# A change to a kernel

A Trainium2 kernel in Tile for eight cores. Each change is traced through the code before it is run; then its result is given, and at the end why.

## The inputs

From the reference program:

~~~python
kernel_name = 'mk_adaln_d1_jaxref_r8_bfe797'
~~~

The reference program's inputs, by name, type and shape, before any split over the cores:

~~~text
L0_attn_u: bfloat16 [2, 2048, 128]
L0_attn_in_proj_w: bfloat16 [642, 128]
L0_attn_conv_w: bfloat16 [384, 4]
L0_attn_conv_b: bfloat16 [384]
L0_attn_conv_w_bw: bfloat16 [384, 4]
L0_attn_conv_b_bw: bfloat16 [384]
L0_attn_dt_bias: bfloat16 [2]
L0_attn_dt_bias_bw: bfloat16 [2]
L0_attn_A_log: bfloat16 [2]
L0_attn_A_b_log: bfloat16 [2]
L0_attn_D: bfloat16 [2]
L0_attn_D_b: bfloat16 [2]
L0_attn_norm_w: bfloat16 [256]
L0_attn_out_proj_w: bfloat16 [128, 256]
L0_ffn_gate_w: bfloat16 [8, 128]
L0_ffn_gate_b: bfloat16 [8]
L0_ffn_expert_bias: bfloat16 [8]
L0_ffn_w1: bfloat16 [8, 128, 512]
L0_ffn_b1: bfloat16 [8, 512]
L0_ffn_w2: bfloat16 [8, 512, 128]
L0_ffn_b2: bfloat16 [8, 128]
L0_c: bfloat16 [2, 128]
L0_wmod: bfloat16 [128, 768]
~~~

## The kernel

This version passes the check below. Parts that the changes do not touch are left out, as marked.

~~~python
import numpy as np
import ml_dtypes
import concourse.bass as bass
from concourse import mybir
from concourse.libnrt import PhysicalAddress, get_dma_mask_from_physical, logical_to_physical_core_id
BF = mybir.dt.bfloat16
F16 = mybir.dt.float16
F32 = mybir.dt.float32
I32 = mybir.dt.int32
ALU = mybir.AluOpType
ACT = mybir.ActivationFunctionType
AX = mybir.AxisListType
def input_shard_spec():
    return {"L0_c": ("core_a", None)}
def _tables():
    i = np.arange(128)
    mf = (i[:, None] > i[None, :]).astype(np.float32)
    mb = (i[:, None] < i[None, :]).astype(np.float32)
    trif = i[:, None] <= i[None, :]
    trib = i[:, None] >= i[None, :]
    bf = np.concatenate([np.eye(128), mf, mb, np.ones((128, 128)), trif, trib], 1)
    core = np.zeros((8, 128, 32), np.float32)
# ... lines 23 to 46 left out
    rt = np.concatenate([np.tile(rt[None], (128, 1)), -i[:, None]], 1).astype(np.float32)
    k = np.arange(1408)
    iota = np.where(k < 1024, (k // 128 - 4) * 512 + k % 128, k)
    iota = np.tile(iota[None], (128, 1)).astype(np.float16)
    return bf.astype(ml_dtypes.bfloat16), core, rt, iota
def kernel(tc, ins, outs):
    nc = tc.nc
    out = outs[0]
    V, S, P, T = nc.vector, nc.scalar, nc.gpsimd, nc.tensor
# ... lines 56 to 63 left out
    def pool_after(start, earlier):
        for one in nc.cur_bb.bb.instructions[start:]:
            if one.engine == mybir.EngineType.Pool:
                tc.add_manual_dep(one, earlier.ins.name, dep, reason="order")
    def behind_pool(later, names):
        for name in names:
            tc.add_manual_dep(later.ins, name, dep, reason="order")
    def pool_names(start):
        return [one.name for one in nc.cur_bb.bb.instructions[start:] if one.engine == mybir.EngineType.Pool]
    def after(later, earlier):
        tc.add_manual_dep(later.ins, earlier.ins.name, dep, reason="order")
# ... lines 75 to 77 left out
    ) as psw, tc.psum_pool(name="psp", bufs=1) as psp, tc.psum_pool(name="psq", bufs=1) as psq:
        def work(name, shape=(128, 512), dt=F32):
            return psw.tile(list(shape), dt, name=name, tag="w")
        def pbank(name, shape=(128, 512), dt=F32):
            return psp.tile(list(shape), dt, name=name, tag="p")
        def qbank(name, shape=(128, 512), dt=F32):
            return psq.tile(list(shape), dt, name=name, tag="q")
        ring = [0]
        def late(name, shape=(128, 512), dt=F32):
            ring[0] += 1
            return (work, pbank, work, qbank)[ring[0] % 4](name, shape, dt)
        def ybank(name, shape=(128, 512), dt=F32):
            return psy.tile(list(shape), dt, name=name, tag="y")
        def act(out, in_, func, **kw):
            return S.activation(out=out, in_=in_, func=func, **kw)
        def rsqrt(dst, src, scale, bias):
            act(dst, src, ACT.Ln, scale=scale, bias=bias)
            return act(dst, dst, ACT.Exp, scale=-0.5)
        S.preload_act_table_set("natural_log_exp_and_others")
        x_sb = sb.tile([128, 4, 128], BF, name="x_sb")
        halo = sb.tile([128, 128], BF, name="halo")
        zer = sb.tile([128, 512], BF, name="zer")
        sel0 = sb.tile([128, 128], BF, name="sel0")
        cbpad = sb.tile([128, 2, 384], BF, name="cbpad")
        b2pad = sb.tile([128, 128], BF, name="b2pad")
        gwpad = sb.tile([128, 128], BF, name="gwpad")
        b1pad = sb.tile([128, 512], BF, name="b1pad")
        epsb = sb.tile([128, 1], F32, name="epsb")
# ... lines 106 to 114 left out
        w_in = sb.tile([128, 5, 128], BF, name="w_in")
        cst = sb.tile([128, 768], BF, name="cst")
        cw = sb.tile([128, 2, 384, 4], BF, name="cw")
        w_dt = sb.tile([2, 128], BF, name="w_dt")
        cT = sb.tile([128, 1], BF, name="cT")
        wmod = sb.tile([128, 768], BF, name="wmod")
        core = sb.tile([128, 32], F32, name="core")
        rt = sb.tile([128, 103], F32, name="rt")
        iota = sb.tile([128, 1408], F16, name="iota")
        hv = sb.tile([128, 3, 2, 2], BF, name="hv")
        nw = sb.tile([128, 2], BF, name="nw")
        w_out = sb.tile([128, 256], BF, name="w_out")
        gb8 = sb.tile([128, 2, 8], BF, name="gb8")
        w1 = sb.tile([128, 8, 512], BF, name="w1")
        w2 = sb.tile([128, 8, 4, 128], BF, name="w2")
# ... lines 130 to 134 left out
        def ld_hv(eng, k, d):
            eng.dma_start(out=hv[:, k, d, :], in_=ins[hvn[k][d]][:].unsqueeze(0).to_broadcast([128, 2]))
        A, Q = nc.scalar, nc.sync
# ... lines 138 to 160 left out
        Q.dma_start(out=rt[:], in_=d_rt[:, :])
        Q.dma_start(out=gb8[:, 0], in_=ins["L0_ffn_gate_b"][:].unsqueeze(0).to_broadcast([128, 8]))
        Q.dma_start(out=gb8[:, 1], in_=ins["L0_ffn_expert_bias"][:].unsqueeze(0).to_broadcast([128, 8]))
        Q.dma_start(out=b1pad[0:8, :], in_=ins["L0_ffn_b1"][:, :])
        Q.dma_start(out=b2pad[0:8, :], in_=ins["L0_ffn_b2"][:, :])
        Q.dma_start(out=iota[:], in_=d_iota[:, :])
        def load_experts(t, gate, order=None):
            g = P.tensor_copy(out=(w2[:, 0:8:4, 0, 0] if t == 2 else w1[:, 0:8:4, 0]), in_=gate)
            if order is not None:
                behind_pool(g, order)
            for e in range(0, 8, 4):
                if t == 2:
                    src = ins["L0_ffn_w2"][e : e + 4, :, :].rearrange("e (f j) m -> f e j m", j=4)
                    Q.dma_start(out=w2[:, e : e + 4], in_=src)
                else:
                    Q.dma_start(out=w1[:, e : e + 4, :], in_=ins["L0_ffn_w1"][e : e + 4, :, :].rearrange("e d f -> d e f"))
        ident, mf, mb, ones = (cst[:, 128 * k : 128 * k + 128] for k in range(4))
        tri = [cst[:, 512:640], cst[:, 640:768]]
        mstrict = [mf, mb]
        pwarm = ybank("pwarm")
        def keep_warm(n, prev=None, bank=None):
            for _ in range(n):
                m = T.matmul(pwarm[:] if bank is None else bank, zer[:, 0:128], zer[:], start=True, stop=True)
                if prev is not None:
                    after(m, prev)
                if bank is not None:
                    prev = m
            return m
# ... lines 189 to 192 left out
        wT = sb.tile([128, 642], BF, name="wT")
        pw = [work("pw0", (128, 512), BF), work("pw1", (128, 130), BF)]
        wTv = wT[:, 0:640].rearrange("d (p g) -> d g p", g=5)
        for g in range(4):
            T.transpose(pw[0][:, 128 * g : 128 * g + 128], w_in[:, g, :], ident)
        tp = T.transpose(pw[1][:, 0:128], w_in[:, 4, :], ident)
        wte = [
            act(wTv[:, 0:4, :], pw[0][:].rearrange("d (g p) -> d g p", g=4), ACT.Copy),
            act(wTv[:, 4, :], pw[1][:, 0:128], ACT.Copy),
        ]
        st = sb.tile([128, 5, 6], F32, name="st")
        mv = sb.tile([128, 5, 2], F32, name="mv")
        rs = sb.tile([128, 5], F32, name="rs")
        nm = sb.tile([128, 5], F32, name="nm")
# ... lines 207 to 213 left out
        ce = sb.tile([128, 2], F32, name="ce")
        act(ce[:, 0:1], cT[:], ACT.Exp, scale=-1.0)
        V.tensor_scalar(out=ce[:, 0:1], in0=ce[:, 0:1], scalar1=1.0, scalar2=None, op0=ALU.add)
        V.reciprocal(out=ce[:, 1:2], in_=ce[:, 0:1])
        sc = sb.tile([128, 1], BF, name="sc")
        sc0 = V.tensor_tensor(out=sc[:], in0=cT[:], in1=ce[:, 1:2], op=ALU.mult)
        after(V.bn_stats(out=st[:, 4, :], in_=halo[:]), sc0)
        V.bn_aggr(out=mv[:, 4, :], in_=st[:, 4, :])
        rsqrt(rs[:, 4:5], mv[:, 4, 1:2], 1.0, epsb[:])
        pm = work("pm", (128, 6))
        for j in range(6):
            pml = T.matmul(pm[:, j : j + 1], wmod[:, 128 * j : 128 * j + 128], sc[:], start=True, stop=True)
        keep_warm(3, tp)
        keep_warm(4, pml)
        xT = sb.tile([128, 512], BF, name="xT")
        pxt = ybank("pxt", (128, 512), BF)
        for c in range(4):
            after(T.transpose(pxt[:, 128 * c : 128 * c + 128], x_sb[:, c, :], ident), tp)
        mod = sb.tile([128, 6], F32, name="mod")
        V.tensor_copy(out=mod[:], in_=pm[:])
        modi = V.tensor_scalar(out=mod[:, 1:5:3], in0=mod[:, 1:5:3], scalar1=1.0, scalar2=None, op0=ALU.add)
        mm2 = sb.tile([128, 2, 2], F32, name="mm2")
        hn = sb.tile([128, 5, 128], BF, name="hn")
        ph = work("ph", (128, 512), BF)
        ph2 = qbank("ph2", (128, 64), BF)
        hT = sb.tile([128, 520], BF, name="hT")
        nms = []
# ... lines 241 to 251 left out
        for c in range(4):
            T.transpose(ph[:, 128 * c : 128 * c + 128], hn[:, c, :], ident)
        tp = T.transpose(ph2[:], hn[0:64, 4, :], ident[0:64, 0:64])
        keep_warm(3, tp)
        T.transpose(pw[1][:, 128:130], w_dt[:], ident[0:2, 0:2])
        hv4 = hT[:, 3:515].rearrange("d (j c) -> d c j", c=4)
        pv4 = ph[:].rearrange("d (c j) -> d c j", c=4)
        V.tensor_scalar(
            out=hv4[:, 0:2], in0=pv4[:, 0:2], scalar1=mod[:, 1:2], scalar2=mod[:, 0:1], op0=ALU.mult, op1=ALU.add
        )
        hte = act(hv4[:, 2:4], pv4[:, 2:4], ACT.Identity, scale=mod[:, 1:2], bias=mod[:, 0:1])
        after(act(xT[:], pxt[:], ACT.Copy), hte)
        for k in range(2):
            V.tensor_scalar(out=mm2[:, k, :], in0=mod[:, 0:2], scalar1=core[:, k : k + 1], scalar2=None, op0=ALU.mult)
            V.tensor_scalar(
                out=hT[:, 0:3] if k == 0 else hT[:, 515:518],
                in0=ph2[:, 32 * k : 32 * k + 3],
                scalar1=mm2[:, k, 1:2],
# ... lines 270 to 272 left out
            )
        after(act(wT[:, 640:642], pw[1][:, 128:130], ACT.Copy), hte)
        wc = sb.tile([128, 2, 4, 384], BF, name="wc")
        for d in range(2):
            for k in range(4):
                wci = (P if d == 1 else V).tensor_tensor(
                    out=wc[:, d, k, :], in0=wT[:, 256:640], in1=cw[:, d, :, k], op=ALU.mult
                )
                if d == 0:
                    after(wci, (hni, modi, modi, modi)[k])
        pdt = pbank("pdt", (128, 16))
        pdt3 = pdt[:].rearrange("p (c k) -> p c k", c=4)
        for c in range(4):
            T.matmul(pdt3[:, c, 0:2], hT[:, 3 + 128 * c : 131 + 128 * c], wT[:, 640:642], start=True, stop=True)
        x16 = sb.tile([128, 2, 2, 4], F32, name="x16")
        e16 = sb.tile([128, 16], F32, name="e16")
        u16 = sb.tile([128, 16], F32, name="u16")
        l16 = sb.tile([128, 16], F32, name="l16")
        dt = sb.tile([128, 2, 2, 4], F32, name="dt")
        av = sb.tile([128, 2, 2, 4], BF, name="av")
        af = sb.tile([128, 2, 2, 4], F32, name="af")
        aneg = sb.tile([128, 2, 2], F32, name="aneg")
# ... lines 295 to 302 left out
        V.scalar_tensor_tensor(out=e16[:], in0=xf, scalar=-1.0, in1=xf, op0=ALU.mult, op1=ALU.max)
        act(e16[:], e16[:], ACT.Exp, scale=-1.0)
        V.tensor_scalar(out=u16[:], in0=e16[:], scalar1=1.0, scalar2=None, op0=ALU.add)
        act(l16[:], u16[:], ACT.Ln)
        v16 = sb.tile([128, 16], F32, name="v16")
        V.tensor_scalar(out=v16[:], in0=u16[:], scalar1=-1.0, scalar2=1e-30, op0=ALU.add, op1=ALU.add)
        V.reciprocal(out=v16[:], in_=v16[:])
        V.tensor_tensor(out=v16[:], in0=v16[:], in1=e16[:], op=ALU.mult)
        V.scalar_tensor_tensor(out=l16[:], in0=l16[:], scalar=1e-30, in1=v16[:], op0=ALU.add, op1=ALU.mult)
        dtf = dt[:].rearrange("p d h i -> p (d h i)")
        V.scalar_tensor_tensor(out=dtf, in0=xf, scalar=0.0, in1=l16[:], op0=ALU.max, op1=ALU.add)
# ... lines 314 to 316 left out
        V.tensor_copy(out=af[:], in_=av[:])
        def off(d, k):
            return 3 + (k - 3 if d == 0 else 3 - k)
        xB = sb.tile([128, 2, 4, 320], BF, name="xB")
        pxx = {}
        pxB = [qbank("pxB0", (128, 4, 64)), work("pxB1", (128, 4, 64))]
        def conv_tok(d):
            first = {}
            for i in range(2):
                pxx[d, i] = ybank(f"px{d}{i}", (128, 2, 256))
            for k in range(5):
                for c in range(4):
                    px, pB = pxx[d, c // 2][:, c % 2, :], pxB[d][:, c, :]
                    if k < 4:
                        o = off(d, k) + 128 * c
                        lhs, rhs = hT[:, o : o + 128], wc[:, d, k]
                    else:
                        lhs, rhs = sel0[:], cbpad[:, d]
                    for t, dst, r in ((c // 2, px, rhs[:, 0:256]), (2, pB, rhs[:, 256:320])):
                        m = T.matmul(dst, lhs, r, start=(t not in first), stop=(k == 4), skip_group_check=True)
                        if t in first:
                            after(m, first[t])
                        else:
                            first[t] = m
        conv_tok(0)
        pxt_ = pbank("psx", (128, 64))
        psx = pxt_[:, 0:32].rearrange("p (d k h c) -> p d k h c", d=2, k=2, h=2)
        ptot = pxt_[:, 32:48].rearrange("p (k h c) -> p k h c", k=2, h=2)
        s0 = T.matmul(pxt_[:], ones, zer[:, 0:64], start=True, stop=False, skip_group_check=True)
        def acc(dst, lhs, rhs):
            after(T.matmul(dst, lhs, rhs, start=False, stop=False, skip_group_check=True), s0)
        for d in range(2):
            for kind in range(2):
# ... lines 350 to 362 left out
        bcbf = sb.tile([128, 2], F32, name="bcbf")
        wst = sb.tile([128, 2, 2, 2, 4], F32, name="wst")
        wsb = sb.tile([128, 2, 2, 2, 4], BF, name="wsb")
        dec = sb.tile([128, 2, 4], F32, name="dec")
        dmsg = sb.tile([128, 2], F32, name="dmsg")
# ... lines 368 to 370 left out
        V.tensor_copy(out=bcbf[:], in_=pxt_[:, 48:50])
# ... lines 372 to 377 left out
        dgath = sb.tile([128, 8, 2], F32, name="dgath")
# ... lines 379 to 383 left out
        gs = sb.tile([128, 4], F32, name="gs")
        mg = mod[:, 2:6:3]
        V.tensor_scalar(out=gs[:, 0:2], in0=mg, scalar1=0.0, scalar2=2.0, op0=ALU.is_ge, op1=ALU.mult)
        V.scalar_tensor_tensor(out=gs[:, 2:4], in0=mg, scalar=-1.0, in1=mg, op0=ALU.mult, op1=ALU.max)
        V.tensor_scalar(out=gs[:, 2:4], in0=gs[:, 2:4], scalar1=0.25, scalar2=None, op0=ALU.max)
        V.scalar_tensor_tensor(out=mg, in0=gs[:, 0:2], scalar=-1.0, in1=gs[:, 2:4], op0=ALU.add, op1=ALU.mult)
        pall = pbank("pall")
        pgw, pwg, pwo, pxg, pgb, pb1 = (pall[:, a:b] for a, b in ((0, 8), (8, 40), (40, 296), (296, 328), (328, 456), (456, 488)))
        p0 = T.matmul(pall[:], ones, zer[:], start=True, stop=False, skip_group_check=True)
        def add(dst, lhs, rhs):
            mm = T.matmul(dst, lhs, rhs, start=False, stop=False, skip_group_check=True)
            after(mm, p0)
            return mm
        wo = sb.tile([128, 256], BF, name="wo")
        V.tensor_scalar(out=wo[:], in0=w_out[:], scalar1=mod[:, 2:3], scalar2=None, op0=ALU.mult)
        nwf = sb.tile([128, 2], F32, name="nwf")
        V.tensor_copy(out=nwf[:], in_=nw[:])
        gwT = sb.tile([128, 8], F32, name="gwT")
        add(pgw, gwpad[:], ident[:, 0:8])
        for j in range(4):
            add(pb1[:, 8 * j : 8 * j + 8], b1pad[:, j:512:4], ident[:, 0:8])
        for h in range(2):
            add(pwo[:, 128 * h : 128 * h + 128], wo[:, 128 * h : 128 * h + 128], ident)
        V.tensor_copy(out=gwT[:], in_=pgw)
        g2 = sb.tile([128, 2, 8], F32, name="g2")
        V.tensor_scalar(out=g2[:, 0], in0=gwT[:], scalar1=mod[:, 4:5], scalar2=None, op0=ALU.mult)
        V.tensor_scalar(out=g2[:, 1], in0=gwT[:], scalar1=mod[:, 3:4], scalar2=None, op0=ALU.mult)
        ghl = sb.tile([128, 2, 2, 8], BF, name="ghl")
        def split(k):
            V.tensor_copy(out=ghl[:, 0, k], in_=g2[:, k])
            V.tensor_tensor(out=ghl[:, 1, k], in0=g2[:, k], in1=ghl[:, 0, k], op=ALU.subtract)
        split(slice(0, 2))
        for k in range(2):
            add(pwg[:, 16:32], ones, ghl[:, k].rearrange("p a e -> p (a e)"))
        woT = sb.tile([128, 2, 128], BF, name="woT")
        for h in range(2):
            V.tensor_scalar(
                out=woT[:, h, :], in0=pwo[:, 128 * h : 128 * h + 128], scalar1=nwf[:, h : h + 1], scalar2=None, op0=ALU.mult
            )
        b1T = sb.tile([128, 8, 4], BF, name="b1T")
        nb1 = sb.tile([128, 8, 4], BF, name="nb1")
        b1f = sb.tile([128, 8, 4], F32, name="b1f")
        V.tensor_copy(out=b1f[:], in_=pb1.rearrange("p (j e) -> p e j", j=4))
        V.tensor_copy(out=b1T[:], in_=b1f[:])
        V.tensor_scalar(out=nb1[:], in0=b1f[:], scalar1=-1.0, scalar2=None, op0=ALU.mult)
        V.scalar_tensor_tensor(out=g2[:, 0], in0=pwg[:, 16:24], scalar=-1.0 / 128.0, in1=g2[:, 0], op0=ALU.mult, op1=ALU.add)
        split(slice(0, 1))
        gdi = sb.tile([128, 2, 128], BF, name="gdi")
        gdf = sb.tile([128, 128], F32, name="gdf")
        P.tensor_scalar(out=gdf[:], in0=ident, scalar1=mod[:, 5:6], scalar2=None, op0=ALU.mult)
        P.tensor_copy(out=gdi[:, 0], in_=gdf[:])
        P.tensor_tensor(out=gdi[:, 1], in0=gdf[:], in1=gdi[:, 0], op=ALU.subtract)
        for k in range(2):
            add(pgb, ones, gdi[:, k, :])
        zs = sb.tile([128, 2, 512], BF, name="zs")
        pzs = [None, None]
        def zproj(h):
            pzs[h] = (ybank if h else work)(f"pz{h}")
            return T.matmul(pzs[h][:], wT[:, 128 * h : 128 * h + 128], hT[:, 3:515], start=True, stop=True)
        def zsilu(h):
            return act(zs[:, h, :], pzs[h][:], ACT.Silu)
        zproj(0)
        conv_tok(1)
        R = sb.tile([128, 2, 2, 4, 128], BF, name="R")
        for h in range(2):
            P.tensor_tensor(
                out=R[:, 1, h],
                in0=tri[1].unsqueeze(1).to_broadcast([128, 4, 128]),
                in1=av[:, 1, h, :].unsqueeze(2).to_broadcast([128, 4, 128]),
                op=ALU.mult,
            )
        for d, h in ((0, 0), (0, 1)):
            for c in range(4):
                V.tensor_scalar(out=R[:, d, h, c, :], in0=tri[d], scalar1=af[:, d, h, c : c + 1], scalar2=None, op0=ALU.mult)
        hvf = sb.tile([128, 4], F32, name="hvf")
        V.tensor_copy(out=hvf[:], in_=hv[:, 2].rearrange("p d h -> p (d h)"))
        DI = sb.tile([128, 4, 128], BF, name="DI")
        dii = P.tensor_tensor(
            out=DI[:],
            in0=ident.unsqueeze(1).to_broadcast([128, 4, 128]),
            in1=hvf[:].unsqueeze(2).to_broadcast([128, 4, 128]),
            op=ALU.mult,
        )
        g0p = nc.gpsimd.partition_id() // 4 * 4
        Dm = sb.tile([128, 4, 2], F32, name="Dm")
        P.tensor_scalar(out=Dm[:], in0=dgath[:, bass.ds(g0p, 4), :], scalar1=-1.0, scalar2=None, op0=ALU.add)
        F = sb.tile([128, 4, 4, 2], F32, name="F")
        P.tensor_tensor(
            out=F[:],
            in0=core[:, 8:24].rearrange("p (j k) -> p j k", j=4).unsqueeze(3).to_broadcast([128, 4, 4, 2]),
            in1=Dm[:].unsqueeze(1).to_broadcast([128, 4, 4, 2]),
            op=ALU.mult,
        )
        P.tensor_scalar(out=F[:], in0=F[:], scalar1=1.0, scalar2=None, op0=ALU.add)
        F2 = sb.tile([128, 4, 2, 2], F32, name="F2")
        P.tensor_tensor(out=F2[:], in0=F[:, :, 0:2, :], in1=F[:, :, 2:4, :], op=ALU.mult)
        cf = sb.tile([128, 4, 2], F32, name="cf")
        P.tensor_tensor(out=cf[:], in0=F2[:, :, 0, :], in1=F2[:, :, 1, :], op=ALU.mult)
        cfi = P.tensor_tensor(out=cf[:], in0=cf[:], in1=core[:, 2:6].unsqueeze(2).to_broadcast([128, 4, 2]), op=ALU.mult)
        dg = sb.tile([128, 4, 2, 128], BF, name="dg")
        dgi = P.tensor_tensor(
            out=dg[:].rearrange("p j h t -> p (j h) t"),
            in0=ident.unsqueeze(1).to_broadcast([128, 8, 128]),
            in1=cf[:].rearrange("p j h -> p (j h)").unsqueeze(2).to_broadcast([128, 8, 128]),
            op=ALU.mult,
        )
        Bw = sb.tile([128, 2, 2, 4, 2, 64], BF, name="Bw")
        def weigh(d, kind):
            return V.tensor_tensor(
                out=Bw[:, d, kind],
                in0=xB[:, d, :, 256:320].unsqueeze(2).to_broadcast([128, 4, 2, 64]),
                in1=wsb[:, d, kind].rearrange("p h c -> p c h").unsqueeze(3).to_broadcast([128, 4, 2, 64]),
                op=ALU.mult,
            )
        xd = sb.tile([128, 2, 4, 256], BF, name="xd")
        lsx = last6
        for d in range(2):
            for i in (0, 2, 1):
                if i == 2:
                    s = act(xB[:, d, :, 256:320], pxB[d][:], ACT.Silu)
                else:
                    s = act(xB[:, d, 2 * i : 2 * i + 2, 0:256], pxx[d, i][:], ACT.Silu)
                after(s, lsx)
                lsx = s
            bw1 = weigh(d, 1)
            if d == 0:
                s = zsilu(0)
                after(s, lsx)
                lsx = s
                for c in range(4):
                    for h in range(2):
                        hs = slice(128 * h, 128 * h + 128)
                        V.tensor_scalar(
                            out=xd[:, 0, c, hs], in0=xB[:, 0, c, hs], scalar1=dt[:, 0, h, c : c + 1], scalar2=None, op0=ALU.mult
                        )
        zproj(1)
        msg = sb.tile([128, 256], BF, name="msg")
        pmsg = qbank("pmsg", (128, 256))
        mfirst = {}
        for c in range(4):
            for h in range(2):
                for d in range(2):
                    m = T.matmul(
                        pmsg[64 * d : 64 * d + 64, 128 * h : 128 * h + 128],
                        Bw[:, d, 1, c, h, :],
                        xB[:, d, c, 128 * h : 128 * h + 128],
                        start=(c == 0 and h == 0),
                        stop=(c == 3),
                        skip_group_check=True,
                    )
                    if c == 0 and h == 0:
                        mfirst[d] = m
                    else:
                        after(m, mfirst[d])
        lastmsg = m
        msgi = V.tensor_copy(out=msg[:], in_=pmsg[:])
        gath = sb.tile([128, 8, 256], BF, name="gath")
        i0 = len(nc.cur_bb.bb.instructions)
        with tc.collective(replica_groups=allc, shared_outs=[gath[:]], sems=1) as cc:
            (recv,) = cc.sems
            inc = cc.remote_dma_broadcast_einops(gath[:], msg[:], remote_sem=recv, repeat="R p f -> S p R f")
            cc.wait_inc(recv, inc, acquire=[gath[:]])
        pool_after(i0, cfi)
        trigger = pool_names(i0)
        behind_pool(dgi, trigger)
        xdi = P.tensor_tensor(
            out=xd[:, 1].rearrange("p c (h t) -> p c h t", h=2),
            in0=xB[:, 1, :, 0:256].rearrange("p c (h t) -> p c h t", h=2),
            in1=dt[:, 1].rearrange("p h c -> p c h").unsqueeze(3).to_broadcast([128, 4, 2, 128]),
            op=ALU.mult,
        )
        behind_pool(xdi, trigger)
        BC = sb.tile([128, 2, 512], BF, name="BC")
        pbt, pct = work("pbt"), work("pct")
        for k in range(4):
            for d in range(2):
                T.matmul(
                    pct[64 * d : 64 * d + 64, :],
                    wc[:, d, k, 320:384],
                    hT[:, off(d, k) : off(d, k) + 512],
                    start=(k == 0),
                    stop=(k == 3),
                )
        for c in range(4):
            for d in range(2):
                T.matmul(
                    pbt[64 * d : 64 * d + 64, 128 * c : 128 * c + 128], xB[:, d, c, 256:320], ident, start=True, stop=True
                )
        s = zsilu(1)
        after(s, lsx)
        last_silu = act(BC[:, 1, :], pct[:], ACT.Silu, bias=bcbf[:, 1:2])
        after(last_silu, s)
        s = act(BC[:, 0, :], pbt[:], ACT.Copy)
        after(s, last_silu)
        last_silu = s
        pre = S.preload_act_table_set("natural_log_exp_and_others")
        after(pre, last_silu)
        WoG = sb.tile([128, 2, 8], BF, name="WoG")
        for h in range(2):
            for k in range(2):
                after(add(pwg[:, 8 * h : 8 * h + 8], wo[:, 128 * h : 128 * h + 128], ghl[:, k, 0, :]), m)
        for c in range(4):
            for k in range(2):
                after(add(pxg[:, 8 * c : 8 * c + 8], xT[:, 128 * c : 128 * c + 128], ghl[:, k, 0, :]), m)
        for h in range(2):
            wgi = V.tensor_scalar(
                out=WoG[:, h, :], in0=pwg[:, 8 * h : 8 * h + 8], scalar1=nwf[:, h : h + 1], scalar2=None, op0=ALU.mult
            )
            after(wgi, msgi)
        cst8 = sb.tile([128, 8], F32, name="cst8")
        V.tensor_tensor(out=cst8[:], in0=gb8[:, 0], in1=gb8[:, 1], op=ALU.add)
        V.tensor_tensor(out=cst8[:], in0=cst8[:], in1=pwg[:, 24:32], op=ALU.add)
        xg = sb.tile([128, 4, 8], F32, name="xg")
        xgi = V.tensor_copy(out=xg[:], in_=pxg.rearrange("p (c e) -> p c e", c=4))
        gbrow = sb.tile([128, 128], F32, name="gbrow")
        gbi = V.tensor_copy(out=gbrow[:], in_=pgb)
        after(xgi, msgi)
        after(gbi, msgi)
        chain = [None]
        def cm(*a, **k):
            m = T.matmul(*a, **k)
            after(m, lastmsg)
            if chain[0] is not None:
                after(m, chain[0])
            chain[0] = m
            return m
        Gm = sb.tile([128, 2, 512], BF, name="Gm")
        pgs = [qbank("pg0"), pbank("pg1")]
        E = sb.tile([128, 2, 2, 4, 128], BF, name="E")
        Ech = sb.tile([128, 2, 512], BF, name="Ech")
        Cch = sb.tile([128, 2, 512], BF, name="Cch")
        M = sb.tile([128, 2, 2, 4, 128], BF, name="M")
        Ms = {}
        def expE(d, h):
            pe = ybank("pe")
            cm(pe[:], mstrict[d], R[:, d, h].rearrange("p i t -> p (i t)"), start=True, stop=True)
            ea = act(E[:, d, h].rearrange("p i t -> p (i t)"), pe[:], ACT.Exp)
            after(ea, lastexp[0])
            lastexp[0] = ea
        def expM(d, h):
            Ms[d, h] = V.tensor_tensor(
                out=M[:, d, h].rearrange("p c t -> p (c t)"),
                in0=Gm[:, d],
                in1=E[:, d, h].rearrange("p c t -> p (c t)"),
                op=ALU.mult,
            )
        lastexp = [pre]
        def expC(h, bank):
            pc = bank("pc")
            for c in range(4):
                for d in range(2):
                    mm = cm(
                        pc[64 * d : 64 * d + 64, 128 * c : 128 * c + 128],
                        av[:, d, h, c : c + 1].to_broadcast([128, 64]),
                        tri[d],
                        start=(c == 0),
                        stop=(c == 3),
                        skip_group_check=True,
                    )
            ea = act(Ech[:, h, :], pc[:], ACT.Exp)
            after(ea, lastexp[0])
            lastexp[0] = ea
            V.tensor_tensor(out=Cch[:, h, :], in0=BC[:, 1, :], in1=Ech[:, h, :], op=ALU.mult)
        expE(0, 0)
        expE(0, 1)
        after(weigh(0, 0), bw1)
        after(weigh(1, 0), msgi)
        for d in range(2):
            for c in range(4):
                cm(
                    pgs[d][:, 128 * c : 128 * c + 128],
                    BC[64 * d : 64 * d + 64, 0, 128 * c : 128 * c + 128],
                    BC[64 * d : 64 * d + 64, 1, 128 * c : 128 * c + 128],
                    start=True,
                    stop=True,
                )
        for d in range(2):
            gmi = V.tensor_tensor(
                out=Gm[:, d].rearrange("p (c t) -> p c t", c=4),
                in0=pgs[d][:].rearrange("p (c t) -> p c t", c=4),
                in1=tri[d].unsqueeze(1).to_broadcast([128, 4, 128]),
                op=ALU.mult,
            )
            after(gmi, msgi)
        load_experts(1, Gm[:, 1, 0:2], [*trigger, xdi.ins.name])
        psts = []
        for h in range(2):
            pst = work("pst", (128, 384))
            psts.append(pst)
            for i in range(3):
                for d in range(2):
                    c = i if d == 0 else 3 - i
                    cm(
                        pst[64 * d : 64 * d + 64, 128 * i : 128 * i + 128],
                        Bw[:, d, 0, c, h, :],
                        xB[:, d, c, 128 * h : 128 * h + 128],
                        start=True,
                        stop=True,
                    )
        expE(1, 0)
        expC(0, qbank)
        expE(1, 1)
        expC(1, pbank)
        for d in range(2):
            for h in range(2):
                expM(d, h)
        H = sb.tile([128, 2, 4, 128], BF, name="H")
        phin = ybank("phin", (128, 2, 128))
        py = {(d, h): ybank(f"y{d}{h}") for d in range(2) for h in range(2)}
        def local(d, h):
            for c in range(4):
                xs = xB[:, d, c, 128 * h : 128 * h + 128]
                dst = py[d, h][:, 128 * c : 128 * c + 128]
                cm(dst, xs, DI[:, 2 * d + h, :], start=(c == 0), stop=False, skip_group_check=True)
                cm(dst, xd[:, d, c, 128 * h : 128 * h + 128], M[:, d, h, c, :], start=False, stop=False, skip_group_check=True)
        for h in range(2):
            for j in range(4):
                cm(
                    phin[:, h, :],
                    dg[:, j, h, :],
                    gath[:, bass.ds(g0t + j, 1), 128 * h : 128 * h + 128].rearrange("p o n -> p (o n)"),
                    start=(j == 0),
                    stop=(j == 3),
                )
        h0 = act(H[:, :, 0, :], phin[:], ACT.Copy)
        after(h0, lastexp[0])
        for i in range(3):
            for h in range(2):
                V.scalar_tensor_tensor(
                    out=H[:, h, i + 1, :],
                    in0=H[:, h, i, :],
                    scalar=dec[:, h, i : i + 1],
                    in1=psts[h][:, 128 * i : 128 * i + 128],
                    op0=ALU.mult,
                    op1=ALU.add,
                )
        local(0, 0)
        local(0, 1)
        local(1, 0)
        local(1, 1)
        for d in range(2):
            for h in range(2):
                for i in range(4):
                    c = i if d == 0 else 3 - i
                    cm(
                        py[d, h][:, 128 * c : 128 * c + 128],
                        H[64 * d : 64 * d + 64, h, i, :],
                        Cch[64 * d : 64 * d + 64, h, 128 * c : 128 * c + 128],
                        start=False,
                        stop=(i == 3),
                        skip_group_check=True,
                    )
        yz = sb.tile([128, 2, 2, 512], BF, name="yz")
        sq = sb.tile([128, 2, 2, 512], BF, name="sq")
        ys = sb.tile([128, 512], BF, name="ys")
        act(ys[:], py[1, 1][:], ACT.Copy)
        for d in range(2):
            for h in range(2):
                src = ys if (d, h) == (1, 1) else py[d, h]
                V.tensor_tensor(out=yz[:, d, h, :], in0=src[:], in1=zs[:, h, :], op=ALU.mult)
                if (d, h) == (1, 1):
                    V.tensor_tensor(out=sq[:, d, h, :], in0=yz[:, d, h, :], in1=yz[:, d, h, :], op=ALU.mult)
                else:
                    act(sq[:, d, h, :], yz[:, d, h, :], ACT.Square)
        w2s = sb.tile([128, 8, 4, 128], BF, name="w2s")
        b2s = sb.tile([128, 128], BF, name="b2s")
        wi = P.tensor_tensor(out=b2s[:], in0=b2pad[:], in1=gbrow[:], op=ALU.mult)
        behind_pool(wi, trigger)
        for e in range(8):
            wi = P.tensor_tensor(out=w2s[:, e], in0=w2[:, e], in1=gbrow[:].unsqueeze(1).to_broadcast([128, 4, 128]), op=ALU.mult)
            behind_pool(wi, trigger)
        pss = [ybank(f"pss{d}", (128, 4, 10)) for d in range(2)]
        pp = [late("pp0", (128, 4, 128)), late("pp1", (128, 4, 128))]
        rr = sb.tile([128, 2, 4], F32, name="rr")
        x2a = sb.tile([128, 4, 128], F32, name="x2a")
        x2 = sb.tile([128, 4, 128], F32, name="x2")
        st2 = sb.tile([128, 4, 6], F32, name="st2")
        mv2 = sb.tile([128, 4, 2], F32, name="mv2")
        lt = sb.tile([128, 2, 4, 8], F32, name="lt")
        lg = sb.tile([128, 4, 8], F32, name="lg")
        pout = ybank("pout", (128, 4, 128))
        poutf = pout[:].rearrange("p c d -> p (c d)")
        chain = [None]
        def ord_(m):
            if chain[0] is not None:
                after(m, chain[0])
            chain[0] = m
            return m
        yv = [[yz[:, d, h, :].rearrange("f (j c) -> f c j", c=4) for h in range(2)] for d in range(2)]
        sv = [[sq[:, d, h, :].rearrange("f (j c) -> f c j", c=4) for h in range(2)] for d in range(2)]
        def project(d):
            for c in range(4):
                for h in range(2):
                    ord_(T.matmul(pss[d][:, c, 0:8], yv[d][h][:, c, :], WoG[:, h, :], start=(h == 0), stop=(h == 1)))
                for h in range(2):
                    ord_(T.matmul(pp[d][:, c, :], yv[d][h][:, c, :], woT[:, h, :], start=(h == 0), stop=(h == 1)))
        def squares(d):
            for c in range(4):
                for h in range(2):
                    ord_(T.matmul(pss[d][:, c, 8:9], sv[d][h][:, c, :], ones[:, 0:1], start=(h == 0), stop=(h == 1)))
        project(0)
        squares(0)
        project(1)
        squares(1)
        chain[0] = lastp = keep_warm(2, chain[0], poutf)
        for d in range(2):
            rsqrt(rr[:, d, :], pss[d][:, :, 8], 1.0 / 256.0, epsb[:])
            V.tensor_tensor(
                out=lt[:, d], in0=pss[d][:, :, 0:8], in1=rr[:, d].unsqueeze(2).to_broadcast([128, 4, 8]), op=ALU.mult
            )
            V.tensor_tensor(out=lg[:], in0=lt[:, d], in1=xg[:] if d == 0 else lg[:], op=ALU.add)
            for c in range(4):
                V.scalar_tensor_tensor(
# ... lines 797 to 805 left out
        oc = sb.tile([128, 4, 8], BF, name="oc")
        oci = P.tensor_copy(out=oc[:], in_=rt[:, 94:102].unsqueeze(1).to_broadcast([128, 4, 8]))
        after(oci, wi)
        every = sb.tile([128, 2, 8, 256], BF, name="every")
        after(P.memset(every[:], 0), oci)
        cpad = sb.tile([128, 8, 128], BF, name="cpad")
        cpe = []
        for g in range(2):
            pcr = late("pcr", (128, 4, 128))
            for k in range(4):
                e = 4 * g + k
                for j in range(4) if e != 1 else ():
                    m = T.matmul(pcr[:, k, :], b1T[:, e, j : j + 1].to_broadcast([128, 128]), w2s[:, e, j, :], start=(j == 0), stop=False)
                    after(m, lastp)
                m = T.matmul(pcr[:, k, :], ident[:, e : e + 1].to_broadcast([128, 128]), b2s[:], start=(e == 1), stop=True)
            keep_warm(2, m, poutf)
            cpe.append(act(cpad[:, 4 * g : 4 * g + 4, :], pcr[:], ACT.Copy))
        rs2 = sb.tile([128, 4], F32, name="rs2")
        nm2 = sb.tile([128, 4], F32, name="nm2")
        hn2 = sb.tile([128, 4, 128], BF, name="hn2")
# ... lines 826 to 828 left out
        V.tensor_tensor(out=lg[:], in0=lg[:], in1=rs2[:].unsqueeze(2).to_broadcast([128, 4, 8]), op=ALU.mult)
        V.tensor_tensor(out=lg[:], in0=lg[:], in1=cst8[:].unsqueeze(1).to_broadcast([128, 4, 8]), op=ALU.add)
        V.scalar_tensor_tensor(out=nm2[:], in0=mv2[:, :, 0], scalar=-1.0, in1=rs2[:], op0=ALU.mult, op1=ALU.mult)
        for c in range(4):
# ... lines 833 to 835 left out
        mx = sb.tile([128, 4], F32, name="mx")
        eq = sb.tile([128, 4, 8], F32, name="eq")
        oh = sb.tile([128, 4, 8], BF, name="oh")
        desc = rt[:, 0:8].unsqueeze(1).to_broadcast([128, 4, 8])
        V.reduce_max(out=mx[:], in_=lg[:], axis=AX.X)
        V.tensor_tensor(out=eq[:], in0=lg[:], in1=mx[:].unsqueeze(2).to_broadcast([128, 4, 8]), op=ALU.is_ge)
        V.tensor_tensor(out=eq[:], in0=eq[:], in1=desc, op=ALU.mult)
        V.reduce_max(out=mx[:], in_=eq[:], axis=AX.X)
        V.tensor_tensor(out=oh[:], in0=desc, in1=mx[:].unsqueeze(2).to_broadcast([128, 4, 8]), op=ALU.is_equal)
        prk = late("prk", (128, 5, 8))
        e1 = sb.tile([128, 4], F32, name="e1")
        key = sb.tile([128, 4], F32, name="key")
        km = sb.tile([128, 4, 8], F32, name="km")
        km1 = sb.tile([128, 4, 8], F32, name="km1")
# ... lines 850 to 852 left out
        V.reduce_sum(out=e1[:], in_=km1[:], axis=AX.X)
        pe_last = [None]
        def mm(*a, **k):
            m = T.matmul(*a, **k)
            if pe_last[0] is not None:
                after(m, pe_last[0])
            pe_last[0] = m
            return m
        ohf = oh[:].rearrange("p c e -> p (c e)")
        m0 = T.matmul(
            prk[:, 0:4, :].rearrange("p c e -> p (c e)"), sel0[:], oc[:].rearrange("p c e -> p (c e)"), start=True, stop=False, skip_group_check=True
        )
        m = T.matmul(prk[:, 0:4, :].rearrange("p c e -> p (c e)"), mb, ohf, start=False, stop=False, skip_group_check=True)
        after(m, m0)
        m0 = m
        for k in range(1, 5):
            m = T.matmul(
                prk[:, k:5, :].rearrange("p c e -> p (c e)"), ones, ohf[:, 0 : 8 * (5 - k)], start=False, stop=False, skip_group_check=True
            )
            after(m, m0)
            m0 = m
        pe_last[0] = keep_warm(5, m0, pout[:].rearrange("p c d -> p (c d)"))
        V.tensor_tensor(out=km[:], in0=prk[:, 0:4, :], in1=oh[:], op=ALU.mult)
        V.reduce_sum(out=key[:], in_=km[:], axis=AX.X)
        pms, hgs, permi = {}, {}, {}
        groups = ((0, 256), (256, 512), (512, 1024), (1024, 1408))
        def perm(g, by):
            k0, k1 = groups[g]
            pms[g] = sb.tile([128, 4, k1 - k0], BF, name="perm" + str(g))
            for c in range(4):
                eng = P if g == 2 and c < 1 else V
                permi[0] = eng.tensor_scalar(
                    out=pms[g][:, c, :], in0=iota[:, k0:k1], scalar1=by[:, c : c + 1], scalar2=None, op0=ALU.is_equal
                )
        perm(0, key)
        perm(1, key)
        cmp = sb.tile([128, 8, 3], F32, name="cmp")
        ovn = sb.tile([128, 8], F32, name="ovn")
        ovx = sb.tile([128, 8, 8], F32, name="ovx")
        ovb = sb.tile([128, 8], F32, name="ovb")
        w8 = sb.tile([128, 8], F32, name="w8")
        slot = sb.tile([128, 4], F32, name="slot")
# ... lines 895 to 900 left out
        V.reduce_sum(out=ovn[:], in_=cmp[:], axis=AX.X)
# ... lines 902 to 907 left out
        V.reduce_sum(out=ovb[:], in_=ovx[:], axis=AX.X)
        V.scalar_tensor_tensor(out=w8[:], in0=ovb[:], scalar=128.0, in1=rt[:, 83:91], op0=ALU.mult, op1=ALU.add)
        rank = sb.tile([128, 4], F32, name="rank")
        wsel = sb.tile([128, 4], F32, name="wsel")
        V.tensor_tensor(out=km1[:], in0=oh[:], in1=w8[:].unsqueeze(1).to_broadcast([128, 4, 8]), op=ALU.mult)
        V.tensor_tensor(out=rank[:], in0=key[:], in1=e1[:], op=ALU.subtract)
        V.reduce_sum(out=wsel[:], in_=km1[:], axis=AX.X)
        V.scalar_tensor_tensor(out=e1[:], in0=e1[:], scalar=0.25, in1=rank[:], op0=ALU.mult, op1=ALU.add)
        V.scalar_tensor_tensor(out=wsel[:], in0=rank[:], scalar=128.0, in1=wsel[:], op0=ALU.is_ge, op1=ALU.mult)
        V.scalar_tensor_tensor(out=slot[:], in0=e1[:], scalar=512.0, in1=wsel[:], op0=ALU.add, op1=ALU.add)
        eo = sb.tile([128, 3, 8], F32, name="eo")
        eof = sb.tile([128, 3], F32, name="eof")
        eoi = sb.tile([128, 3], I32, name="eoi")
        ohb = sb.tile([128, 3], BF, name="ohb")
        V.tensor_tensor(out=ovb[:], in0=ovb[:], in1=ovn[:], op=ALU.add)
# ... lines 923 to 928 left out
        V.reduce_sum(out=eof[:], in_=eo[:], axis=AX.X)
        V.tensor_scalar(out=eoi[:], in0=eof[:], scalar1=7.0, scalar2=None, op0=ALU.min)
        V.tensor_scalar(out=ohb[:], in0=eof[:], scalar1=rt[:, 102:103], scalar2=0.0, op0=ALU.add, op1=ALU.is_equal)
        perm(2, key)
        idh = sb.tile([128, 128], F16, name="idh")
        onh = sb.tile([128, 128], F16, name="onh")
        P.tensor_copy(out=idh[:], in_=ident)
        P.tensor_copy(out=onh[:], in_=ones)
        srow = sb.tile([128, 512], F16, name="srow")
        pT = sb.tile([128, 11, 512], BF, name="pT")
        def gather(g):
            k0, k1 = groups[g]
            w = k1 - k0
            hgs[g] = sb.tile([128, w], BF, name="hg" + str(g))
            pgt = ybank("pgt")
            for c in range(4):
                mm(pgt[:, 0:w], hn2[:, c, :], pms[g][:, c, :], start=(c == 0), stop=(c == 3))
            act(hgs[g][:], pgt[:, 0:w], ACT.Identity, scale=mod[:, 4:5], bias=mod[:, 3:4])
        hr = sb.tile([128, 11, 4, 128], BF, name="hr")
        yg = sb.tile([128, 11, 128], BF, name="yg")
        regs, hri = {}, {}
        on_act = (1, 8, 9, 10)
        def ereg(eng, name, b):
            if b < 8:
                return slice(b, b + 1)
            if (name, b) not in regs:
                regs[name, b] = eng.value_load(eoi[0:1, b - 8 : b - 7], min_val=0, max_val=7)
            return bass.ds(regs[name, b], 1)
        def loads(b):
            ereg(T, "t", b)
        ybks = {}
        last = [None]
        def first_layer(b):
# ... lines 962 to 965 left out
            for j in range(4):
                mm(
                    ph_[:, j, :],
                    w1[:, es, j:512:4].rearrange("p o f -> p (o f)"),
                    hgs[g][:, hb : hb + 128],
                    start=True,
                    stop=(b < 8),
                )
                if b >= 8:
                    mm(
                        ph_[:, j, :], b1pad[:, j:512:4], ohb[:, b - 8 : b - 7].to_broadcast([128, 128]), start=False, stop=True
                    )
            if b >= 8:
# ... lines 979 to 987 left out
        def second_layer(b):
# ... lines 989 to 1000 left out
            if b >= 8:
                mm(ybk[:, b % 4, :], ohb[:, b - 8 : b - 7].to_broadcast([128, 128]), b2s[:], start=False, stop=True)
        def outputs(b0, b1_):
            if b0 < 8:
                V.tensor_tensor(out=yg[:, b0:b1_, :], in0=ybks[b0 // 4][:], in1=cpad[:, b0:b1_, :], op=ALU.add)
            else:
                act(yg[:, b0:b1_, :], ybks[b0 // 4][:, 0 : b1_ - b0, :], ACT.Copy)
        pouts = {}
        def scatter(half, b0, b1_):
            if half not in pouts:
                pouts[half] = late("pouts", (128, 2, 128))
            for bb in range(b0, b1_):
                for c in range(2):
                    t0 = 128 * (2 * half + c)
                    mm(
# ... lines 1016 to 1019 left out
                        stop=(bb == final),
                        skip_group_check=True,
                    )
        def transposed(b):
            (P if b > 8 else V).tensor_scalar(out=pT[:, b, :], in0=srow[:], scalar1=128.0 * b, scalar2=None, op0=ALU.is_equal)
# ... lines 1025 to 1031 left out
        sdg = sb.tile([128, 4, 128], F16, name="sdg")
# ... lines 1033 to 1047 left out
        psl = ybank("psl")
        mm(psl[:], onh[:], sdg[:].rearrange("p c t -> p (c t)"), start=True, stop=True)
        loads(10)
        act(srow[:], psl[:], ACT.Identity, bias=rt[:, 102:103])
# ... lines 1052 to 1075 left out
        mine = sb.tile([128, 2, 256], BF, name="mine")
# ... lines 1077 to 1103 left out
        of = out[:, :, :].rearrange("b l d -> (b l) d").rearrange("(r p c) d -> p r (c d)", r=8, p=128)
# ... lines 1105 to 1107 left out
~~~

## The check

Each version is built for the chip and then run in the instruction-level simulator with its race detector on. The run must end, and the outputs must be finite and agree with the reference within bounds. A version can fail by a data race, a semaphore race, a deadlock, NaN or inf, wrong values, a read of memory that it has not written, or a refusal by the build. The simulator fills memory that was never written with NaN and refuses most reads of bytes that still belong to an earlier tile. Tile gives a tile its slot at its first write; tiles of one tag take their slots in the order in which the code first writes them, while other ready work may be reordered; a deadlock over slots is found when the kernel is built.

## Change 1, to the kernel above

~~~diff
--- before.py
+++ after.py
@@ -517,6 +517,25 @@
                             out=xd[:, 0, c, hs], in0=xB[:, 0, c, hs], scalar1=dt[:, 0, h, c : c + 1], scalar2=None, op0=ALU.mult
                         )
         zproj(1)
+        BC = sb.tile([128, 2, 512], BF, name="BC")
+        pbt, pct = work("pbt"), work("pct")
+        for k in range(4):
+            for d in range(2):
+                lastpct = T.matmul(
+                    pct[64 * d : 64 * d + 64, :],
+                    wc[:, d, k, 320:384],
+                    hT[:, off(d, k) : off(d, k) + 512],
+                    start=(k == 0),
+                    stop=(k == 3),
+                )
+        for c in range(4):
+            for d in range(2):
+                m = T.matmul(
+                    pbt[64 * d : 64 * d + 64, 128 * c : 128 * c + 128], xB[:, d, c, 256:320], ident, start=True, stop=True
+                )
+                after(m, lastpct)
+        lastpbt = m
+        bci = V.tensor_copy(out=BC[:, 0, :], in_=pbt[:])
         msg = sb.tile([128, 256], BF, name="msg")
         pmsg = qbank("pmsg", (128, 256))
         mfirst = {}
@@ -533,10 +552,12 @@
                     )
                     if c == 0 and h == 0:
                         mfirst[d] = m
+                        after(m, lastpbt)
                     else:
                         after(m, mfirst[d])
         lastmsg = m
         msgi = V.tensor_copy(out=msg[:], in_=pmsg[:])
+        after(msgi, bci)
         gath = sb.tile([128, 8, 256], BF, name="gath")
         i0 = len(nc.cur_bb.bb.instructions)
         with tc.collective(replica_groups=allc, shared_outs=[gath[:]], sems=1) as cc:
@@ -553,29 +574,10 @@
             op=ALU.mult,
         )
         behind_pool(xdi, trigger)
-        BC = sb.tile([128, 2, 512], BF, name="BC")
-        pbt, pct = work("pbt"), work("pct")
-        for k in range(4):
-            for d in range(2):
-                T.matmul(
-                    pct[64 * d : 64 * d + 64, :],
-                    wc[:, d, k, 320:384],
-                    hT[:, off(d, k) : off(d, k) + 512],
-                    start=(k == 0),
-                    stop=(k == 3),
-                )
-        for c in range(4):
-            for d in range(2):
-                T.matmul(
-                    pbt[64 * d : 64 * d + 64, 128 * c : 128 * c + 128], xB[:, d, c, 256:320], ident, start=True, stop=True
-                )
         s = zsilu(1)
         after(s, lsx)
         last_silu = act(BC[:, 1, :], pct[:], ACT.Silu, bias=bcbf[:, 1:2])
         after(last_silu, s)
-        s = act(BC[:, 0, :], pbt[:], ACT.Copy)
-        after(s, last_silu)
-        last_silu = s
         pre = S.preload_act_table_set("natural_log_exp_and_others")
         after(pre, last_silu)
         WoG = sb.tile([128, 2, 8], BF, name="WoG")
@@ -585,20 +587,6 @@
         for c in range(4):
             for k in range(2):
                 after(add(pxg[:, 8 * c : 8 * c + 8], xT[:, 128 * c : 128 * c + 128], ghl[:, k, 0, :]), m)
-        for h in range(2):
-            wgi = V.tensor_scalar(
-                out=WoG[:, h, :], in0=pwg[:, 8 * h : 8 * h + 8], scalar1=nwf[:, h : h + 1], scalar2=None, op0=ALU.mult
-            )
-            after(wgi, msgi)
-        cst8 = sb.tile([128, 8], F32, name="cst8")
-        V.tensor_tensor(out=cst8[:], in0=gb8[:, 0], in1=gb8[:, 1], op=ALU.add)
-        V.tensor_tensor(out=cst8[:], in0=cst8[:], in1=pwg[:, 24:32], op=ALU.add)
-        xg = sb.tile([128, 4, 8], F32, name="xg")
-        xgi = V.tensor_copy(out=xg[:], in_=pxg.rearrange("p (c e) -> p c e", c=4))
-        gbrow = sb.tile([128, 128], F32, name="gbrow")
-        gbi = V.tensor_copy(out=gbrow[:], in_=pgb)
-        after(xgi, msgi)
-        after(gbi, msgi)
         chain = [None]
         def cm(*a, **k):
             m = T.matmul(*a, **k)
@@ -608,7 +596,7 @@
             chain[0] = m
             return m
         Gm = sb.tile([128, 2, 512], BF, name="Gm")
-        pgs = [qbank("pg0"), pbank("pg1")]
+        pgs = [qbank("pg0"), work("pg1")]
         E = sb.tile([128, 2, 2, 4, 128], BF, name="E")
         Ech = sb.tile([128, 2, 512], BF, name="Ech")
         Cch = sb.tile([128, 2, 512], BF, name="Cch")
@@ -665,6 +653,20 @@
                 op=ALU.mult,
             )
             after(gmi, msgi)
+        for h in range(2):
+            wgi = V.tensor_scalar(
+                out=WoG[:, h, :], in0=pwg[:, 8 * h : 8 * h + 8], scalar1=nwf[:, h : h + 1], scalar2=None, op0=ALU.mult
+            )
+            after(wgi, gmi)
+        cst8 = sb.tile([128, 8], F32, name="cst8")
+        V.tensor_tensor(out=cst8[:], in0=gb8[:, 0], in1=gb8[:, 1], op=ALU.add)
+        V.tensor_tensor(out=cst8[:], in0=cst8[:], in1=pwg[:, 24:32], op=ALU.add)
+        xg = sb.tile([128, 4, 8], F32, name="xg")
+        xgi = V.tensor_copy(out=xg[:], in_=pxg.rearrange("p (c e) -> p c e", c=4))
+        gbrow = sb.tile([128, 128], F32, name="gbrow")
+        gbi = V.tensor_copy(out=gbrow[:], in_=pgb)
+        after(xgi, gmi)
+        after(gbi, gmi)
         load_experts(1, Gm[:, 1, 0:2], [*trigger, xdi.ins.name])
         psts = []
         for h in range(2):
~~~

### Trace

1. The diff, hunk by hunk.
 - Hunk 1: the `BC` tile and the `pct`/`pbt` matmuls (tag "w") move ahead of the message matmuls. `lastpct`, `lastpbt` and `bci` are new, and `bci` copies `pbt` on the Vector engine.
 - Hunk 2: the first `pmsg` matmul of each d goes `after(m, lastpbt)`, and `msgi` goes after `bci`.
 - Hunk 3: the old block is removed, with the ScalarE copy of `pbt` and its place in the `last_silu` chain.
 - Hunk 4: `WoG`, `cst8`, `xg` and `gbrow` readers of `pall` leave their place.
 - Hunk 5: `pg1` moves from tag "p" to tag "w".
 - Hunk 6: the `pall` readers come back after the `Gm` loop, ordered after `gmi`.

2. Operands of the moved matmuls, in code order. `pct` reads `wc[:, d, k, 320:384]` and `hT[:, off(d, k) : off(d, k) + 512]`. `off` runs 0..3 for d=0 and 6..3 for d=1, so columns reach 518 of 520, and the filling of `hT` and `wc` stands far earlier. `pbt` reads `xB[:, d, c, 256:320]`, filled for both d by the `i == 2` Silu in the loop just before `zproj(1)`. Every operand is written above the new position.

3. Do the tag "w" slots hold? The buffer count is in a left-out line, but `pw0`/`pw1` and the two `pst` tiles are live together, so at least 2; take 2. First writes in order: `pz0`, `pxB1`, `pct`, `pbt`, `pg1`, `pst`(h=0), `pst`(h=1). `pct` needs `pz0` or `pxB1` released; `zsilu(0)` reads `pz0` and the d=1, i=2 Silu reads `pxB1`. Both are ScalarE work that depends on none of the moved matmuls. The later `zsilu(1)` reads `pz1`, which is tag "y". `pct` and `pbt` therefore obtain slots.

4. Does `pmsg` waiting on `lastpbt` make a ring? `pmsg` → `lastpbt` → `lastpct` → slots released by the Silus of step 3. `bci` needs only `pbt`; `msgi` needs `pmsg` and `bci`. None of the Silus needs `msgi` or the collective, so the chain runs one way.

5. Release of `pct` and `pbt`, and `pg1`. `pbt` ends with `bci`, `pct` with the Silu `last_silu = act(BC[:, 1, :], pct[:], ACT.Silu, bias=bcbf[:, 1:2])`. The `pg1` matmuls read both halves of `BC`, so by data they follow both readers; a slot is free by the time they can run. `pst`(h=0) takes the other slot. `pst`(h=1) needs a third, so it waits for `pg1` to be released by `gmi` at d=1.

6. Can that wait close a cycle through `cm`? The order on TensorE is `expE(0,0)`, `expE(0,1)`, pg0 c=0..3, pg1 c=0..3, pst h=0, pst h=1, `expE(1,0)`, `expC(0, qbank)`, `expE(1,1)`, `expC(1, pbank)`. `gmi` at d=1 reads `pgs[1]` and `tri` and is ordered after `msgi`; all of these precede pst h=1. Nothing it needs lies later in the chain, so the question closes there.

7. Tag "p" next. `pall` is now followed directly by `pc` of `expC(1, pbank)`. `pall` is released by its last readers, `wgi`, `cst8`, `xgi`, `gbi`; three kinds carry `after(..., gmi)`. Had `pg1` stayed on "p", `gmi` would need `pg1`, `pg1` the release of `pall`, and that release `gmi`. The line `pgs = [qbank("pg0"), work("pg1")]` breaks that ring. `pc` then waits on `gbi` → `gmi` → pg1, all earlier than `expC(1)`.

8. Tag "q": `pmsg`, `pg0`, `pc` of `expC(0, qbank)`. `msgi` releases `pmsg`, the d=0 `Gm` product releases `pg0`. The order of first writes is as it was.

9. Which `m` do the later `add` calls name? The removed block did not assign `m`; the new `pbt` loop does. But the message loop assigns it afterwards, so `after(add(...), m)` still names `lastmsg`. The first `pmsg` matmul names `lastpbt`, set before `m` is rebound. No self-reference.

10. Values read from `pall` after the move: `pwg[:, 0:16]` and `pxg` receive their `add` matmuls above the new reading position, `pwg[:, 24:32]` and `pgb` earlier still, and no `add` stands between the old and new positions of the readers. The sums read are the same. Consumers `gbrow` (`b2s`, `w2s`), `xg`, `cst8` and `WoG` (`project`) stand below; `load_experts(1, ...)` reads only `Gm`. The tile `WoG` itself is still created ahead of its writer.

11. Legality of `bci`: a Vector read of fp32 PSUM into a bf16 SBUF half, one PSUM input; the Trainium skill's PSUM page allows VectorE reads of PSUM of any dtype. `bci` writes `BC[:, 0]`, the Silu writes `BC[:, 1]`, from two banks; disjoint bytes.

12. Accumulation bits. `pct` opens d=0 in partitions 0–63 and d=1 in 64–127, different quadrants, so the interleaved starts do not clear one another; per the skill's PSUM page the zero region is bank × written quadrants. `pbt` and `pg1` use start and stop on every matmul, so no partial sum waits in a bank. `pg1` is written only by row tiles 64–127 and `pg0` only by 0–63, in separate banks, so the page's row-tile collision does not arise.

13. Activation tables. `pre` now follows the Silu of `BC[:, 1]` directly. `zsilu(1)` precedes that Silu and the xB Silus precede `zsilu(1)` through `lsx`; the removed ScalarE Copy carried no other wait that the Exp work needs, as `lastexp = [pre]`. No Silu is left free to fall behind the table load.

14. Weighing. The collective's Pool lists (`i0`, `trigger`) gain no Pool instruction. The riskiest new access is the first write of `pg1` in tag "w", squeezed between `pbt`/`pct` and the two `pst`; it is closed by `bci` and the `BC[:, 1]` Silu ahead of it and by `gmi` behind it. The forecast is that the version builds without a slot cycle and yields the same numbers.

Verdict before the run: it passes the check (chance of passing: 90 in 100).

### Result

The version passed the check.

## Why change 1 passed

A near version deadlocked:

~~~text
concourse.bass_interp.DeadlockException: Deadlock detected!
Tile pg1_606 (needed by I-623, InstMatmult from kernel.py::592) is waiting for a slot of tag 'p' of pool 'psp' (bufs=1); all of that tag's slots are held by pall_406.
If the tiles on a line above must be live at the same time, raise bufs= for their tag or give some of them another tag.
Core 0, ins I-624, InstMatmult from kernel.py::592 deadlocked waiting for instruction I-623, InstMatmult from kernel.py::592 to start in instruction I-624
Core 0, ins I-625, InstMatmult from kernel.py::592 deadlocked waiting for instruction I-624, InstMatmult from kernel.py::592 to start in instruction I-625
[cut]
~~~

From that version to this one:

~~~diff
--- before.py
+++ after.py
@@ -597,5 +597,5 @@
             return m
         Gm = sb.tile([128, 2, 512], BF, name="Gm")
-        pgs = [qbank("pg0"), pbank("pg1")]
+        pgs = [qbank("pg0"), work("pg1")]
         E = sb.tile([128, 2, 2, 4, 128], BF, name="E")
         Ech = sb.tile([128, 2, 512], BF, name="Ech")
~~~

The tightest place is the single slot of tag "p". The change puts the last readers of `pall` behind the `Gm` products: `after(wgi, gmi)`, `after(xgi, gmi)`, `after(gbi, gmi)`, where `gmi` is the d=1 product, which reads `pgs[1]`. With `pgs = [qbank("pg0"), pbank("pg1")]` the order closes a ring: the first `pg1` matmul needs the slot, `pall` keeps it until those readers have run, they wait for `gmi`, and `gmi` waits for `pg1`. The near version's message names this pair: `pg1_606` waits for a slot of tag 'p' (bufs=1), held by `pall_406`. The two versions differ only in the line `pgs = [qbank("pg0"), work("pg1")]`.

With `pg1` in tag "w", its slot comes from earlier "w" tiles. `pbt` is released by `bci`, and `pct` by the Silu into `BC[:, 1, :]`; neither needs `gmi`. The next tile of tag "p" is `pc` of `expC(1, pbank)`, which lies behind the `pg1` matmuls in the `cm` chain, so waiting for `pall` there closes no ring.

The deciding rule, that a tile gets its slot at its first write and keeps it until its readers are done, follows from the check above, which states the first write, from Tile's release of a tile only after all its accesses, and from the message, which shows the slot still held. In the kernel before the change `wgi`, `xgi` and `gbi` were ordered behind `msgi`, which does not need `pg1`, so `pg1` could follow `pall`.

The trace in hindsight. The forecast was right. Step 7 decided it: it traced the ring through `pall`, `pg1` and `gmi`, and the near version's message shows one link of it, `pg1` waiting for the slot that `pall` holds; the other links are read from the code. Step 3 takes two slots for tag "w" because the pool's line is left out; that is an assumption, though on the smallest count that the live pairs allow. The pass settles that the "w" order of steps 3, 5 and 6 builds without a cycle, and that the moved reads of `pall` in step 10 give the right values in the simulator. Steps 11 and 12 rest on the PSUM page for the chip; no run on a chip is shown.

To carry over. When readers of a PSUM tile in a one-slot tag are ordered behind a later instruction, check whether that instruction needs the next tile of the same tag; if so, raise `bufs=` for the tag, order the readers behind an instruction that does not need that tile, or give that tile another tag, in which a slot must be free or come free without it.
